# A change to a kernel

A Trainium2 kernel in raw Bass. Each change is traced through the code before it is run; then its result is given, and at the end why.

## The inputs

From the reference program:

~~~python
kernel_name = 'mk_gnn_ffn_d1_gnn_r8_21ac81'
~~~

The reference program's inputs, by name, type and shape:

~~~text
x: float32 [6250, 256]
src: int32 [206250]
dst: int32 [206250]
L0_gnn_W1: float32 [256, 256]
L0_gnn_b1: float32 [256]
L0_gnn_W2: float32 [256, 256]
L0_gnn_b2: float32 [256]
L0_ffn_Wr: float32 [256, 8]
L0_ffn_br: float32 [8]
L0_ffn_ln_g: float32 [8, 256]
L0_ffn_ln_b: float32 [8, 256]
L0_ffn_W1: float32 [8, 256, 1024]
L0_ffn_b1: float32 [8, 1024]
L0_ffn_W2: float32 [8, 1024, 256]
L0_ffn_b2: float32 [8, 256]
~~~

## The kernel

This version passes the check below. Parts that the changes do not touch are left out, as marked.

~~~python
import math
from contextlib import ExitStack
import concourse.bass as bass
from concourse import mybir
P = 128
D = 256
KF = D // P
NODES = 6250
BLOCKS = -(-NODES // P)
PAD_NODES = BLOCKS * P
ROWS = PAD_NODES + P
EDGES = 206250
# ... lines 13 to 51 left out
BANK = 512
# ... lines 53 to 60 left out
BANKS = 4
COUNT_SCALE = 0.25
STEP = 2
BANK_ITEMS = 5
SPAN = BANK_ITEMS * STEP
BANKS_ALL = NODES // SPAN
COLS = -(-BANKS_ALL // P)
# ... lines 68 to 77 left out
X_LOADS = 7
PAD_DST = 1 << 14
DENSE = 40
TAKEN = BLOCKS - DENSE
TAKE_MOST = 35
TAKE_LAST = 31
TAKES = [(g, j) for g in range(TAKEN) for j in range(TAKE_MOST if g < TAKEN - 1 else TAKE_LAST)]
TAKE_RING, TAKE_GROUP = 8, 5
TAKE_HOTS, HOT_LAG = 3, 10
ADJ_HALF, ADJ_RING = (BLOCKS + 1) // 2, 3
TAKE_GROUPS = -(-len(TAKES) // TAKE_GROUP)
TAKE_FROM, TAKE_END = 40, 505
TAKE_AT = [TAKE_FROM + i * (TAKE_END - TAKE_FROM) // len(TAKES) for i in range(len(TAKES))]
BANKS_D = DENSE * P // SPAN
COLS_D = BANKS_D // P
LAST = [(P * (b + 1) - 1) // SPAN for b in range(DENSE)]
# ... lines 94 to 99 stand in the diff
XW_LAST = XW_FIRST + (COLS - 1) * XW_EACH
LATE = BLOCKS - XW_LAST
LOW_LATER = 2
COL_BLOCKS = P * SPAN // P
PARTS = 5
ROW = D + EXPERTS
W_COLS = KF * HIDDEN
HELD = 4
W_GAP = 4
W_PLACES = EXPERTS + W_GAP
W_AT = [1 + (14 * i) // 5 for i in range(2 * EXPERTS)]
TOP_ENDS = (8, 16, 24, 28, 49)
EARLY_GROUPS = TOP_ENDS.index(EARLY) + 1
TOP_MOST = max(e - a for a, e in zip((0,) + TOP_ENDS, TOP_ENDS))
TOP_VALUE = 2048
VALUES = -(-PAD_NODES // TOP_VALUE)
# ... lines 116 to 125 left out
assert NODES % SPAN == 0 and BLOCKS % X_LOADS == 0 and P % STEP == 0 and COLS + 2 <= X_LOADS
assert KF * HIDDEN == HB * D and TOP_ENDS[-1] == BLOCKS and VALUES * LATE_TILES <= BANK
assert W_AT[-1] < BLOCKS - 4
assert GROUPS * GRP == EDGE_TILES and HTURNS * HRING == GROUPS and TURNS * U == BLOCKS
assert R % LANES == 0 and G < BANKS and ITEMS <= ADJ_ITEMS and ADJ_ITEMS <= ITEM_COLS * P and PAIR_TURNS * M == PAIRS
# ... lines 131 to 135 left out
class Kernel:
# ... lines 137 to 139 left out
    def sb(self, name, shape, dt):
        return self.ctx.enter_context(self.nc.sbuf_tensor(name, shape, dt))
    def dr(self, name, shape, dt):
        return self.nc.dram_tensor(name, shape, dt, kind="Internal").ap()
def local(nc, st, tag=""):
    def banks(name, shape, dt):
        n = -(-shape[1] // BANK) * BANK
        return st.enter_context(nc.psum_tensor(name + tag, [P, n], dt))[0:shape[0], 0:shape[1]]
# ... lines 148 to 154 left out
    st.callback(give_back)
    return lambda name, shape, dt: st.enter_context(nc.sbuf_tensor(name + tag, shape, dt)), banks, sem
# ... lines 157 to 166 left out
def build_constants(k):
# ... lines 168 to 201 left out
    k.adj_in = [k.nc.alloc_semaphore(f"adj_in{q}") for q in range(ADJ_RING)]
    k.oh_at = (k.top - SLOTS_R * (P + CELLS2) * 2) // 64 * 64
    k.ring_at = (k.top - ADJ_RING * ADJ_HALF * P * 2) // 64 * 64
    k.adj_ring = nc.alloc_sbuf_tensor_at("adj_ring", [P, ADJ_RING, ADJ_HALF * P], fp16, offset=k.ring_at)
# ... lines 206 to 211 left out
ROW_ORDER = [r for n in range(BLOCKS) for r in rows_at(n)]
ROW_PLACE = {r: i for i, r in enumerate(ROW_ORDER)}
DONE = ([a + LAG_SUM + SUM_PARTS - 1 for a in LAST]
        + [max(n for n, (g, j) in zip(TAKE_AT, TAKES) if g == t) for t in range(TAKEN)])
DONE[0] = FIRST_AT + FIRST_PARTS - 1
ENDED = sorted(range(BLOCKS), key=lambda b: (DONE[b], b < DENSE))
PLACE = {b: i for i, b in enumerate(ENDED)}
def load_adj(k, eng, m):
    b, a = m // 2, m % 2 * ADJ_HALF
    n = min(ADJ_HALF, BLOCKS - a)
    eng.dma_start(k.adj_ring[:, m % ADJ_RING, 0:n * P], k.adj[b][:, a * P:(a + n) * P]).then_inc(k.adj_in[m % ADJ_RING], 16)
class Order:
    def __init__(self, taken):
# ... lines 225 to 227 left out
        self.takes = {}
        begin = PARTS
        for g in range(BLOCKS - self.dense):
            end = PARTS * (1 + (g + 1) * (self.dense - 3) // TAKEN) + 1
            items = [i for i, (t, j) in enumerate(TAKES) if t == g]
            for i in items:
                self.takes[i] = begin + (i - items[0]) * (end + 1 - begin) // len(items)
            begin, done[self.dense + g] = end + 1, self.takes[items[-1]]
# ... lines 236 to 269 left out
def build_layer_one(k, gst):
    nc = k.nc
    own = lambda name, shape, dt: gst.enter_context(nc.sbuf_tensor(name, shape, dt))
    k.fits_flag = {}
    k.rows = [own("rows0", [P, BLOCKS, 2 * D], fp16), nc.alloc_sbuf_tensor_at("rows1", [P, BLOCKS, 2 * D], fp16, offset=k.top)]
    xs = k.rows[1][:].bitcast(fp32)
    with ExitStack() as st:
        sb, pb, sem = local(nc, st)
        pool_of = k.rows[0][:].bitcast(i32).rearrange("p b d -> p (b d)")
# ... lines 279 to 288 left out
        taken = carve(TAKEN * 2 * TAKE_MOST).rearrange("p (g j k) -> p g j k", g=TAKEN, k=2)
# ... lines 290 to 310 left out
        long = sb("m_long", [P, COLS * BANK_ITEMS + TAKEN], fp32)
        long_any = sb("m_long_any", [P, 1], fp32)
        deg = sb("m_deg", [P, COLS, BANK_ITEMS, STEP], fp32)
        node_i = sb("m_node_i", [P, SPAN], i32)
        node_h = sb("m_node_h", [P, SPAN], i32)
        node_lane = sb("m_node_lane", [P, SPAN], bf16)
        node_block = sb("m_node_block", [P, SPAN], bf16)
# ... lines 318 to 320 left out
        start_val = sb("m_start_val", [P, TAKEN], fp32)
        starts = sb("m_starts", [P, TAKEN + 1], fp32)
        take_i = sb("m_take_i", [P, TAKEN], i32)
        take_at = sb("m_take_at", [P, 2], fp32)
        take_base = sb("m_take_base", [P, TAKEN], i32)
# ... lines 326 to 337 left out
        to_lane = spare[:, 0:SPAN * P].rearrange("p (r n) -> p r n", r=SPAN)
        spare = spare[:, SPAN * P:]
        in_block = spare[:, 0:SPAN * COL_BLOCKS].rearrange("p (r b) -> p r b", r=SPAN)
        spare = spare[:, SPAN * COL_BLOCKS:]
        spread = spare[:, 0:SPAN * COLS * COL_BLOCKS].rearrange("p (r c b) -> p r c b", r=SPAN, c=COLS)
        below = oh_cell[:].rearrange("p r c -> p (r c)")[:, SLOTS_R * CELLS2 - ALL_ITEMS:]
        x_odd_at = k.oh_at + -(-2 * (2 * EDGE_TILES + 2 * COL_ITEMS) // 64) * 64
        x_odd = nc.alloc_sbuf_tensor_at("m_x_odd", [P, X_EACH, D], fp32, offset=x_odd_at)
        assert x_odd_at + X_EACH * D * 4 <= k.oh_at + 2 * (SLOTS_R * (P + CELLS2) - ALL_ITEMS)
        spare = oh_lane[:].rearrange("p r v -> p (r v)")
        junk_v, junk_a = (spare[:, n * EDGE_TILES:(n + 1) * EDGE_TILES].bitcast(bf16) for n in range(2))
        edges_h = spare[:, 2 * EDGE_TILES:2 * EDGE_TILES + 2 * COL_ITEMS].bitcast(i32).rearrange("p (j e) -> p j e", j=BANK_ITEMS)
        w = sb("m_w", [P, KF, D], fp32)
        brow = sb("m_b1", [P, D], fp32)
        x_even = sb("m_x_even", [P, TAKE_RING, D], fp32)
        x_bufs = (x_even, x_odd)
        act_in = sb("m_act_in", [P, 3, D], fp32)
        take_oh = sb("m_take_oh", [P, TAKE_HOTS * TAKE_GROUP, P], fp16)
        took = x_even[:].bitcast(fp16)
        assert nc.sbuf_base <= k.oh_at, nc.sbuf_base - k.oh_at
        ps = st.enter_context(nc.psum_tensor("mp", [P, BANKS * BANK], fp32))
        ps_o = [pb(f"mp_o{q}", [P, 2 * D], fp32) for q in range(2)]
        ps_x = [pb(f"mp_x{q}", [P, 2 * D], fp32) for q in range(2)]
        io_done, ones_done, signed_ready, below_ready, le_ready = (sem("m_" + x) for x in ("io", "ones", "signed", "below", "le_n"))
        (ids, step, heads_in, w_in, b_in, signs, tiles_ready, fine, first_ready, lanes_ready, codes_ready, t_done,
         t_copied, deg_ready, turn_ready, deg_t_done, rooted, dinv_ready, long_ready, long_done, fits_ready,
         var_ready, std_done, norm_ready, hi_done, lo_done) = (sem("m_" + x) for x in (
             "ids", "step", "heads_in", "w_in", "b_in", "signs", "tiles", "fine", "first", "lanes", "codes", "t_done",
             "t_copied", "deg", "turn", "deg_t", "rooted", "dinv", "long", "long_done", "fits", "var", "std",
             "norm", "hi", "lo"))
        (cells_ready, lane_ready, cell_ready, bank_done, emptied, looped, summed, half, agg_ready, act_ready,
         hi2_done, lo2_done, w_summed, w_ready, xw_done, xw_ready) = (sem("m_" + x) for x in (
             "cells", "lane_oh", "cell_oh", "bank", "emptied", "looped", "summed", "half", "agg", "act", "hi2", "lo2",
             "w_summed", "w_ready", "xw", "xw_ready"))
        valued, starts_sum, starts_ready, taken_in, take_ready, take_hot, take_used, rows0_out = (sem("m_" + x) for x in (
            "valued", "starts_sum", "starts", "taken_in", "take", "take_hot", "take_used", "rows0_out"))
        took_in = [sem(f"m_took{r}") for r in range(TAKE_RING)]
        xt_in = [sem(f"m_xt_in{g}") for g in range(X_LOADS)]
        x_in = [sem(f"m_x_in{g}") for g in range(X_LOADS)]
        chunk_in = [sem(f"m_chunk{c}") for c in range(COLS)]
        got = [sem(f"m_got{c}") for c in range(COLS)]
        stored = [sem(f"m_stored{q}") for q in range(2)]
        block = st.enter_context(nc.Block())
        ps_n = ps[:, 0:COLS * SPAN]
        ps_l = ps[0:1, BANK:BANK + 1]
        ps_starts = ps[:, 3 * BANK:3 * BANK + TAKEN]
        def bank(n):
            return ps[:, (n % BANKS) * BANK:(n % BANKS + 1) * BANK]
        def slot(n):
            return n % RING_BANKS * BANK_ITEMS
        def ps_late(b):
            return (ps_x[0], ps_x[1], ps_o[1])[(b - XW_LAST) % 3][:, 0:D]
        def dst_blocks(n):
            return sorted({n * SPAN // P, (n * SPAN + SPAN - 1) // P})
        def turned(b):
            g, o = b // X_EACH, b % X_EACH * P
            return xs[:, g * X_EACH:(g + 1) * X_EACH, :].rearrange("p b d -> p (b d)").rearrange(
                "p (c n) -> p c n", c=KF)[:, :, o:o + P]
        def halves(ap):
            return ap.rearrange("p (c n) -> p c n", c=KF)
        def xw_between(c):
            return range(XW_FIRST + (c - 1) * XW_EACH, XW_FIRST + c * XW_EACH)
        def at_lag(n, lag):
            return [b for b in ENDED if DONE[b] + lag == n]
        def copies(c):
            return 2 * len(FOLDS) * (c + 1) if c < COLS_D else 2 * len(FOLDS) * COLS_D + len(FOLDS)
        def ps_sum(b):
# ... lines 405 to 407 left out
        def _(sp):
# ... lines 409 to 445 left out
            def together():
                def store_rows(g):
                    n = BLOCKS // X_LOADS
                    sp.wait_ge(lo_done, last_row(g) + 1)
                    sp.dma_start(k.rows_d[0][g * n * P:(g + 1) * n * P, :].rearrange("(b p) d -> p b d", p=P),
                                 k.rows[0][:, g * n:(g + 1) * n, :]).then_inc(rows0_out, 16)
# ... lines 452 to 466 left out
                for n in range(STEPS):
# ... lines 468 to 470 left out
                    if n == BANKS_D:
                        sp.wait_ge(bank_done, BANKS_D)
# ... lines 473 to 476 left out
                    for b in at_lag(n, LAG_LOW):
                        sp.wait_ge(lo2_done, PLACE[b] + 1)
                        sp.dma_start(k.rows_d[1][b * P:(b + 1) * P, :], k.rows[1][:, b, :]).then_inc(k.rows1_out, 16)
# ... lines 480 to 485 left out
        def _(pool):
            nc.gpsimd.iota(base_i[:], pattern=[[SPAN * P, COLS], [STEP, BANK_ITEMS]], base=0, channel_multiplier=SPAN).then_inc(ids, 1)
            nc.gpsimd.iota(ints[:], pattern=[[1, P]], base=0, channel_multiplier=0).then_inc(io_done, 1)
            nc.gpsimd.iota(node_i[:], pattern=[[1, SPAN]], base=0, channel_multiplier=SPAN).then_inc(io_done, 1)
# ... lines 490 to 496 left out
            nc.gpsimd.iota(take_base[:], pattern=[[P, TAKEN]], base=DENSE * P, channel_multiplier=0).then_inc(io_done, 1)
# ... lines 498 to 510 left out
            for g in range(TAKEN):
# ... lines 512 to 514 left out
            pool.wait_ge(taken_in, 16 * TAKEN)
            def loop(b):
                pool.wait_ge(emptied, LAST[b] + 1)
                nc.gpsimd.tensor_tensor(counts[:, b % 2, b, :], counts[:, b % 2, b, :], k.self_loop[:], ALU.add).then_inc(looped, 1)
            def take(i):
# ... lines 520 to 522 left out
                pool.indirect_dma_start(out=took[:, r, :], out_offset=None, in_=k.rows_d[0],
                                        in_offset=bass.IndirectOffsetOnAxis(ap=k.take_src[:, i:i + 1], axis=0)).then_inc(took_in[r], 16)
            def together():
                takes = iter(range(len(TAKES)))
                i = next(takes)
                for n in range(STEPS):
# ... lines 529 to 535 left out
                    while i is not None and n >= (TAKE_FROM - 12 if i < TAKE_RING else TAKE_AT[i - TAKE_RING]):
                        take(i)
                        i = next(takes, None)
# ... lines 539 to 541 left out
        def _(dve):
# ... lines 543 to 577 left out
            nc.vector.memset(starts[:, TAKEN:], float(EDGES + (TAKE_MOST - TAKE_LAST) * P))
# ... lines 579 to 596 left out
            def turners():
# ... lines 598 to 600 left out
                for out, node, n in ((to_lane, node_lane, P), (in_block, node_block, COL_BLOCKS)):
                    nc.vector.tensor_tensor(out, bc(k.lane_b[:, None, 0:n], [P, SPAN, n]), bc(node[:, :, None], [P, SPAN, n]),
# ... lines 603 to 613 left out
            def begin():
                dve.wait_ge(starts_sum, 1)
                link(nc.vector.tensor_copy(starts[:, 0:TAKEN], ps_starts))
                for n, gs in enumerate((slice(0, TAKEN - 1), slice(TAKEN - 1, TAKEN))):
                    nc.vector.tensor_scalar(take_i[:, gs], starts[:, gs], take_at[:, n:n + 1], None, ALU.add).then_inc(starts_ready, 1)
                over = long[:, COLS * BANK_ITEMS:]
                link(nc.vector.tensor_tensor(over, starts[:, 1:], starts[:, 0:TAKEN], ALU.subtract))
# ... lines 621 to 656 left out
            nc.vector.tensor_scalar(k.fits[:], ps_l, 0.5, None, ALU.is_lt).then_inc(fits_ready, 1)
            dve.wait_ge(le_ready, 1)
            counted = ps_n.rearrange("p (c j t) -> p c j t", j=BANK_ITEMS, t=STEP)
# ... lines 660 to 662 left out
            shape = [P, COLS, SPAN, COL_BLOCKS]
# ... lines 664 to 666 left out
            def lows(rows):
                for r in rows:
                    dve.wait_ge(hi_done, ROW_PLACE[r] + 1)
                    src = turned(r) if r < XW_LAST else halves(ps_late(r))
                    nc.vector.scalar_tensor_tensor(halves(k.rows[0][:, r, D:2 * D]), src, scale_in[:, r:r + 1],
                                                   halves(k.rows[0][:, r, 0:D]), ALU.mult, ALU.subtract).then_inc(lo_done, 1)
            def combine(b):
                i = PLACE[b]
                q = i % 3
                dve.wait_ge(summed, i + 1)
                if i >= 3:
                    dve.wait_ge(lo2_done, i - 2)
# ... lines 679 to 686 left out
            def low_half(b):
                i = PLACE[b]
                dve.wait_ge(hi2_done, i + 1)
                nc.vector.tensor_tensor(k.rows[1][:, b, D:2 * D], act_in[:, i % 3, :], k.rows[1][:, b, 0:D],
                                        ALU.subtract).then_inc(lo2_done, 1)
            def takes():
                nc.vector.tensor_copy(k.take_src[:], taken.rearrange("p g j k -> p (g j) k")[:, 0:len(TAKES), 0]).then_inc(take_ready, 1)
                for g in range(TAKEN):
                    n = TAKE_MOST if g < TAKEN - 1 else TAKE_LAST
# ... lines 696 to 709 left out
            def together():
                dve.wait_ge(b_in, 16)
                for n in range(STEPS):
                    if n < BANKS_D:
                        if n % LANE_BANKS == 0:
                            m = min(LANE_BANKS, BANKS_D - n)
# ... lines 716 to 738 left out
                    if n == 4:
                        dve.wait_ge(taken_in, 16 * TAKEN)
                        takes()
# ... lines 742 to 752 left out
        def _(pe):
# ... lines 754 to 771 left out
            def count_below(c):
                pe.wait_ge(signed_ready, c + 1)
                pe.wait_ge(below_ready, c + 1)
                for t, src in enumerate((signed, below)):
                    per = src[:, c * COL_ITEMS:(c + 1) * COL_ITEMS].rearrange("p (w j) -> p w j", j=BANK_ITEMS)
                    for j in range(BANK_ITEMS):
                        at = c * SPAN + j * STEP + t
                        mm = nc.tensor.matmul(ps_n[:, at:at + 1], per[:, :, j], one_h[:], start=True, stop=True)
# ... lines 780 to 797 left out
            for c in range(1, COLS):
                turn(c)
                count_below(c - 1)
                if c == 4:
                    pe.wait_ge(valued, TAKEN)
                    nc.tensor.matmul(ps_starts, k.ones[:], start_val[:], start=True, stop=True).then_inc(starts_sum, 1)
            pe.wait_ge(long_ready, 1)
            nc.tensor.matmul(ps_l, long_any[:], k.ones[:, 0:1], start=True, stop=True).then_inc(long_done, 1)
# ... lines 806 to 808 left out
            for r in range(SPAN):
                mm = nc.tensor.matmul(ps_o[0][:, 0:COLS * COL_BLOCKS], to_lane[:, r, :], spread[:, r].rearrange("p c b -> p (c b)"),
                                      start=r == 0, stop=r == SPAN - 1)
# ... lines 812 to 819 left out
            def sum_part(b, part, parts):
                q = b % 2
                order = [s for s in ROW_ORDER if s != b] + [b]
                if part == 0:
                    if b >= 2:
                        pe.wait_ge(agg_ready, PLACE[b - 2] + 1)
                    pe.wait_ge(emptied, LAST[b] + 1)
                if b == 0:
                    pe.wait_ge(lo_done, ROW_PLACE[order[(part + 1) * BLOCKS // parts - 1]] + 1 if part < parts - 1 else BLOCKS)
                for i in range(part * BLOCKS // parts, (part + 1) * BLOCKS // parts):
                    s = order[i]
                    if s == b:
                        pe.wait_ge(looped, b + 1)
                    mm = nc.tensor.matmul(ps_o[q], counts[:, q, s, :], k.rows[0][:, s, :], start=i == 0, stop=i == BLOCKS - 1)
                if part == parts - 1:
                    mm.then_inc(summed, 1)
            def take(i):
                g, j = TAKES[i]
                b, r, h = DENSE + g, i % TAKE_RING, i // TAKE_GROUP
                if j == 0 and g >= 2:
                    pe.wait_ge(agg_ready, PLACE[b - 2] + 1)
# ... lines 841 to 843 left out
                nc.tensor.matmul(ps_sum(b), take_oh[:, h % TAKE_HOTS * TAKE_GROUP + i % TAKE_GROUP, :], took[:, r, :], start=j == 0,
                                 stop=False).then_inc(take_used, 1)
                if i + 1 == len(TAKES) or TAKES[i + 1][0] > g:
                    nc.tensor.matmul(ps_sum(b), k.ident_h[:], k.rows[0][:, b, :], start=False, stop=True).then_inc(summed, 1)
            def together():
                pe.wait_ge(t_copied, copies(COLS - 1))
                for n in range(max(DONE) + 1):
                    if n < BANKS_D:
                        if n % LANE_BANKS == 0:
                            pe.wait_ge(lane_ready, n // LANE_BANKS + 1)
                            pe.wait_ge(cell_ready, n // LANE_BANKS + 1)
                        if n >= BANKS:
                            pe.wait_ge(emptied, n - BANKS + 1)
                        for i in range(BANK_ITEMS):
                            mm = nc.tensor.matmul(bank(n)[:, i * CELLS2:(i + 1) * CELLS2], oh_lane[:, slot(n) + i, :],
                                                  oh_cell[:, slot(n) + i, :], start=True, stop=True)
                        mm.then_inc(bank_done, 1)
                    if n < LATE:
                        weigh_late(XW_LAST + n)
                    if FIRST_AT <= n < FIRST_AT + FIRST_PARTS:
                        sum_part(0, n - FIRST_AT, FIRST_PARTS)
                    for i, at in enumerate(TAKE_AT):
                        if at == n:
                            take(i)
                    for b in range(1, DENSE):
# ... lines 869 to 874 stand in the diff
        def _(act):
            act.wait_ge(ones_done, 1)
            nc.scalar.activation(k.held_act[:], k.ones[:, 0:1], ACT.Sign)
            act.wait_ge(cells_ready, 1)
            act.wait_ge(heads_in, 16)
            for c in range(SEEK_V, COLS):
                if c > SEEK_V:
                    act.wait_ge(signs, c - SEEK_V)
                nc.scalar.activation(junk_a, heads, ACT.Sign, bias=aim_neg[:, c, 0:1],
                                     accum_out=cnt[:, c:c + 1]).then_inc(signs, 1)
            act.wait_ge(signs, COLS - SEEK_V)
            def refine(c):
                act.wait_ge(chunk_in[c], 16)
                for j in range(FINE_V, BANK_ITEMS):
                    o = (j - FINE_V) * CHUNK
# ... lines 890 to 906 left out
            for c in range(COLS):
                beside = list(xw_between(c + 1)) if c + 1 < COLS else []
                if c == 4:
                    act.wait_ge(io_done, 8)
                    act.wait_ge(first_ready, COLS)
                    for g in range(TAKEN):
                        a, o = divmod((DENSE + g) * P, P * SPAN)
                        part, j = o // SPAN, o % SPAN // STEP
# ... lines 915 to 936 left out
            def empty(n):
                act.wait_ge(bank_done, n + 1)
                items = bank(n)[:, 0:BANK_ITEMS * CELLS2].rearrange("p (a h d) -> p h a d", a=BANK_ITEMS, d=STEP)
                first_dst = n * SPAN
                for b in dst_blocks(n):
                    q = b % 2
                    if b >= 2 and b * P >= first_dst:
                        act.wait_ge(stored[q], 16 * (b // 2))
                        act.wait_ge(summed, PLACE[b - 2] + 1)
                    lo, hi = max(b * P, first_dst), min((b + 1) * P, first_dst + SPAN)
# ... lines 947 to 949 left out
                last.then_inc(emptied, 1)
            def together():
                for n in range(STEPS):
                    if n < BANKS_D:
# ... lines 954 to 956 left out
                    for r in rows_at(n):
# ... lines 958 to 961 left out
                        nc.scalar.activation(halves(k.rows[0][:, r, 0:D]), turned(r) if r < XW_LAST else halves(ps_late(r)), ACT.Copy,
                                             scale=scale_in[:, r:r + 1]).then_inc(hi_done, 1)
                    for b in at_lag(n, LAG_HIGH):
                        act.wait_ge(act_ready, PLACE[b] + 1)
                        nc.scalar.activation(k.rows[1][:, b, 0:D], act_in[:, PLACE[b] % 3, :], ACT.Copy).then_inc(hi2_done, 1)
            act.wait_ge(fits_ready, 1)
            choose(k, nc.scalar, together)
def build_general_tables(k, gst):
    nc = k.nc
    own = lambda name, shape, dt: gst.enter_context(nc.sbuf_tensor(name, shape, dt))
# ... lines 972 to 977 left out
    with ExitStack() as st:
        sb, pb, sem = local(nc, st)
        spare = k.rows[0][:].bitcast(i32).rearrange("p b d -> p (b d)")
# ... lines 981 to 1013 left out
        ps_deg = pb("tp_deg", [P, BLOCKS], fp32)
        ps_tot = pb("tp_tot", [P, BLOCKS], fp32)
        ps_win = pb("tp_win", [ITEM_COLS, P], fp32)
        ps_t = [pb(f"tp_t{i}", [P, P], fp32) for i in range(4)]
        ps_in = pb("tp_in", [BLOCK_WINS, BLOCKS], fp32)
# ... lines 1019 to 1025 left out
        block = st.enter_context(nc.Block())
# ... lines 1027 to 1042 left out
        def _(dve):
            def apart():
# ... lines 1045 to 1127 left out
                link(nc.vector.tensor_scalar(bank_row[:], win_row[:], BANKS - 1, 9, ALU.bitwise_and, ALU.logical_shift_left))
# ... lines 1129 to 1157 left out
        def _(pool):
            def apart():
# ... lines 1160 to 1165 left out
                for c in range(ITEM_COLS):
                    if c >= 4:
                        pool.wait_ge(cell_ready, c - 3)
                    for rows, name in ((rows_s, "src"), (rows_d, "dst")):
                        pool.indirect_dma_start(
                            out=rows[:, c % 4, :], out_offset=None, in_=k.io[name].rearrange("(t e) -> t e", e=P),
# ... lines 1172 to 1174 left out
        def _(pe):
            def apart():
# ... lines 1177 to 1196 left out
                for c in range(ITEM_COLS):
                    for j, rows, ready in ((0, rows_l, lane_ready), (1, rows_c, cell_ready)):
# ... lines 1199 to 1201 left out
                        nc.tensor.transpose(ps_t[(2 * c + j) % 4][:], rows[:, c % 4, :], k.ident[:]).then_inc(t_done, 1)
            apart()
def build_general_rows(k):
    nc = k.nc
    xs = k.rows[1][:].bitcast(fp32)
    with ExitStack() as st:
        sb, pb, sem = local(nc, st)
# ... lines 1209 to 1212 left out
        block = st.enter_context(nc.Block())
# ... lines 1214 to 1219 left out
        def _(dve):
# ... lines 1221 to 1225 left out
            def apart():
# ... lines 1227 to 1232 left out
                for b in range(BLOCKS):
                    hi, lo = k.rows[0][:, b, 0:D], k.rows[0][:, b, D:2 * D]
# ... lines 1235 to 1245 left out
def build_general_adjacency(k):
    nc = k.nc
    with ExitStack() as st:
        sb, pb, sem = local(nc, st)
# ... lines 1250 to 1255 left out
        ps = st.enter_context(nc.psum_tensor("jp", [P, BANKS * BANK], fp32))
        (iota_done, cells_ready, lane_ready, cell_ready, item_done, emptied, zeroed, block_ready, zeros_set, looped, held) = (
            sem("j_" + x) for x in ("iota", "cells", "lane", "cell", "item", "emptied", "zeroed", "block", "zeros", "looped", "held"))
        stored = [sem(f"j_stored{q}") for q in range(2)]
        block = st.enter_context(nc.Block())
        def bank(j):
            return ps[:, (j % BANKS) * BANK:(j % BANKS) * BANK + CELLS]
# ... lines 1263 to 1300 left out
        def _(pe):
            regs = [nc.tensor.alloc_register(f"j_plan{m}") for m in range(max(len(b) + len(w) for _, b, w in PLAN_PARTS))]
            def items(i, q, uses, first):
                for base, places, waits in PLAN_PARTS:
                    n = len(places) + len(waits)
                    nc.tensor.load(regs[0:n], k.plan[0:1, bass.ds(i * PLAN + base, n)])
                    banks = [nc.tensor.snap(g, min_val=0, max_val=(BANKS - 1) * BANK) for g in regs[0:len(places)]]
                    begun = [nc.tensor.snap(g, min_val=1, max_val=WINS) for g in regs[len(places):n]]
                    for j, r in enumerate(places):
# ... lines 1310 to 1314 left out
                        nc.tensor.matmul(ps[:, bass.ds(banks[j], CELLS)], oh_lane[:, r, :], oh_cell[:, r, :],
# ... lines 1316 to 1320 left out
        def _(act):
            regs = [nc.scalar.alloc_register(f"j_end{m}") for m in range(BLOCK_WINS)]
            def empty(i, q, uses, first):
# ... lines 1324 to 1327 left out
                def zero(j):
                    act.wait_ge(emptied, i * BLOCK_WINS + (j + 1))
                    nc.scalar.activation(bank(j), zeros[:], ACT.Copy).then_inc(zeroed, 1)
                for j in range(BLOCK_WINS):
                    act.wait_ge(item_done, ends[j])
                    nc.scalar.activation(counts[:, q, :, j * WIN:(j + 1) * WIN],
                                         bank(j).rearrange("p (h d) -> p h d", d=WIN), ACT.Copy,
                                         scale=COUNT_SCALE).then_inc(emptied, 1)
                    if j:
                        zero(j - 1)
                zero(BLOCK_WINS - 1)
                nc.scalar.activation(k.held_act[:], k.ones[:, 0:1], ACT.Copy).then_inc(block_ready, 1)
            def apart():
                act.wait_ge(zeros_set, 1)
                for j in range(BANKS):
# ... lines 1343 to 1355 left out
def build_general_layer(k):
    nc = k.nc
    with ExitStack() as st:
        sb_, pb_, sem_ = local(nc, st)
        sb, pb = (lambda name, shape, dt: sb_("s" + name, shape, dt)), (lambda name, shape, dt: pb_("s" + name, shape, dt))
# ... lines 1361 to 1367 left out
        ps_o = [pb(f"p_o{i}", [P, 2 * D], fp32) for i in range(2)]
        ps_a = pb("p_a", [P, D], fp32)
        ps_h = pb("p_h", [P, D], fp32)
        w_in, summed, half, agg_ready, agg_t_done, agg_copied, h_done, pre_ready, act_ready, hi_done, lo_done = (
            sem("_" + s) for s in ("w_in", "summed", "half", "agg", "agg_t", "agg_copied", "h", "pre", "act", "hi", "lo"))
        adj_in = [sem(f"_adj_in{q}") for q in range(2)]
        block = st.enter_context(nc.Block())
        WEIGHTS = 32
        rows = k.rows[0]
        @block.sync
        def _(sp):
            def body():
                sp.dma_start(w[:], k.io["L0_gnn_W1"].rearrange("(c p) n -> p c n", p=P)).then_inc(w_in, 16)
                sp.dma_start(brow[:], k.io["L0_gnn_b1"][None, :].to_broadcast([P, D])).then_inc(w_in, 16)
                for b in range(BLOCKS):
# ... lines 1383 to 1385 left out
                    sp.dma_start(adj[:, q, :], k.adj[b]).then_inc(adj_in[q], 16)
            body()
        @block.tensor
        def _(pe):
            def sum_part(b, part):
                q = b % 2
                if part == 0:
                    pe.wait_ge(adj_in[q], 16 * (b // 2 + 1))
                    if b >= 2:
                        pe.wait_ge(agg_ready, b - 1)
                for s in range(part * BLOCKS // PARTS, (part + 1) * BLOCKS // PARTS):
                    mm = nc.tensor.matmul(ps_o[q], adj[:, q, s * P:(s + 1) * P], rows[:, s, :], start=s == 0,
# ... lines 1398 to 1426 left out
        def _(act):
# ... lines 1428 to 1432 left out
            def body():
                for b in range(BLOCKS):
# ... lines 1435 to 1437 left out
                    nc.scalar.activation(k.rows[1][:, b, 0:D], pre[:, q, :], ACT.Copy).then_inc(hi_done, 1)
            body()
        @block.vector
        def _(dve):
# ... lines 1442 to 1451 left out
            def body():
                dve.wait_ge(w_in, WEIGHTS)
                for b in range(BLOCKS):
# ... lines 1455 to 1462 left out
                    nc.vector.tensor_tensor(k.rows[1][:, b, D:2 * D], pre[:, q, :], k.rows[1][:, b, 0:D],
# ... lines 1464 to 1467 left out
def layer_two(k, order, shared):
    nc = k.nc
    sb_, pb_, sem_ = shared
    sb, pb = (lambda name, shape, dt: sb_("r" + name, shape, dt)), (lambda name, shape, dt: pb_("r" + name, shape, dt))
# ... lines 1472 to 1484 left out
    junk = sb("_junk", [P, EXPERTS - 2, D], fp32)
    k.took_at = nc.sbuf_base
    took = sb("_took", [P, TAKE_RING, 2 * D], fp16)
    take_oh = sb("_take_oh", [P, 2 * TAKE_GROUP, P], fp16)
    k.x2_at = nc.sbuf_base
    x2 = sb("_x2", [P, 2, D], fp32)
    xn = sb("_xn", [P, 2, D], fp32)
    k.brow_at = nc.sbuf_base
    brow = sb("_b", [P, D], fp32)
    e_oh_lane = sb("_e_oh_lane", [P, LIST_RING, 2 * EARLY_TURN, P], fp16)
    sb("_room", [P, D], fp32)
    k.small_at = nc.sbuf_base
    adj = k.adj_ring
    br = sb("_br", [P, EXPERTS], fp32)
    stats = sb("_stats", [P, 2, 6], fp32)
    mv = sb("_mv", [P, 2, 2], fp32)
    sq = sb("_sq", [P, BLOCKS, 2], fp32)
# ... lines 1502 to 1508 stand in the diff
    rest = sb("_rest", [P, TOP_MOST, EXPERTS], fp32)
    inner = sb("_inner", [P, TOP_MOST, EXPERTS], fp32)
    pick = sb("_pick", [P, TOP_MOST], fp32)
    gap = sb("_gap", [P, TOP_MOST], fp32)
    ex = sb("_ex", [P, TOP_MOST], fp32)
    gate = sb("_gate", [P, 2, TOP_MOST], fp32)
    val_i = k.logits[:].bitcast(i32).rearrange("p b e -> p (b e)")[:, 0:BLOCKS]
    assert nc.sbuf_base <= k.ring_at, nc.sbuf_base - k.ring_at
    def early(name, shape, dt):
        o = early_at[0]
        n = math.prod(shape[1:]) * (2 if dt in (fp16, bf16) else 4)
        early_at[0] = o + -(-n // 32) * 32
        assert early_at[0] <= early_end
        return nc.alloc_sbuf_tensor_at(name + k.tag, shape, dt, offset=o)
    going = early("e_going", [P, EXPERTS, EARLY], fp32)
    tot = early("e_tot", [P, EXPERTS, EARLY], fp32)
    cum = early("e_cum", [P, EXPERTS, EARLY], fp32)
    ranks = early("e_ranks", [P, EARLY, EXPERTS], fp32)
    past = going[:].rearrange("p e b -> p (e b)").rearrange("p (b e) -> p b e", e=EXPERTS)
    spread = tot[:].rearrange("p e b -> p (e b)").rearrange("p (b e) -> p b e", e=EXPERTS)
    full_i = early("e_full_i", [P, EXPERTS], i32)
    full = early("e_full", [P, EXPERTS], fp32)
    joined = early("e_joined", [P, EXPERTS], fp32)
    bounds = early("e_bounds", [P, 1 + EXPERTS], fp32)
    slot_f = early("e_slot_f", [P, 2, EARLY], fp32)
    place = early("e_slot", [P, 2, EARLY], i32)
    part_i = early("e_part_i", [P, 2, 2, EARLY], i32)
    tile_b = early("e_tile_b", [P, EARLY, 2, 2], bf16)
    lane_s = early("e_lane", [P, EARLY, 2, 2], bf16)
    tile_row = early("e_tile_row", [P, EARLY_TILES], bf16)
    oh_tile = early("e_oh_tile", [P, LIST_RING, 2 * EARLY_TURN, EARLY_TILES], fp16)
    unit_at = early("e_unit_at", [1, EARLY_PAIRS], fp32)
    te = early("e_te", [1, EARLY_PAIRS], fp32)
    le = cum[0:1].rearrange("o e b -> o (e b)")[:, 0:EARLY_PAIRS * (EXPERTS - 1)].rearrange("o (u e) -> o u e", e=EXPERTS - 1)
    found = early("e_found", [P, EARLY_VALUES, EARLY_TILES], fp32)
    total = early("e_total", [P, EARLY_TILES], fp32)
    value_base = early("e_value_base", [P, EARLY_VALUES, EARLY_TILES], fp32)
    k.banks = [pb(f"p_bank{n}", [P, BANK], fp32) for n in range(8)]
    ps_o, ps_g = k.banks[0:2], k.banks[4:6]
    ps_a, ps_h, ps_s = k.banks[2][:, 0:D], k.banks[3][:, 0:D], k.banks[6]
    ps_tot, ps_in = (ps_s[:, n * EARLY * EXPERTS:(n + 1) * EARLY * EXPERTS] for n in range(2))
    ps_s = ps_s[:, 0:(2 * KF + HB) * EXPERTS]
    ps_v = k.banks[7][:, 0:EARLY_VALUES * EARLY_TILES]
    (w_in, summed, half, agg_ready, agg_t_done, agg_copied, h_done, pre_ready, x2_ready, step,
     var_ready, root, xn_ready, logit, zero_set, zero_out) = (
        sem("_" + s) for s in ("w_in", "summed", "half", "agg", "agg_t", "agg_copied", "h", "pre", "x2",
                                "step", "var", "root", "xn", "logit", "zero_set",
                                "zero_out"))
    wr_in, eps_set = sem("_wr_in"), sem("_eps_set")
    raw_in, w_hi, w_lo, w_out, small_in, small_t, top, gap_ready, exp_done, gates_ready, gates_out = (
        sem("_" + s) for s in ("raw_in", "w_hi", "w_lo", "w_out", "small_in", "small_t", "top", "gap", "exp", "gates",
                                "gates_out"))
    base_set, both_ready, routed, pre_done, lanes_ready, hot_ready, tiles_ready, turn_done, listed = (
        sem("o_" + x) for x in ("base", "both", "s", "pre", "lanes", "hot", "tiles", "turn", "listed"))
    adj_in = k.adj_in
    took_in = [sem(f"_took_in{r}") for r in range(TAKE_RING)]
    half_used, take_hot, take_used = (sem("_" + s) for s in ("half_used", "take_hot", "take_used"))
# ... lines 1566 to 1578 left out
    rows = k.rows[1]
    free_after = [-(-(k.back_at + (i + 1) * 2 * W_COLS * 2 - k.top) // (2 * D * 2)) - 1 for i in range(2 * (EXPERTS - HELD - 1))]
    assert ADJ_HALF - 1 not in free_after and free_after[-1] < BLOCKS - 1 and k.back_at >= k.ring_at + 2 * ADJ_HALF * P * 2
    assert (2 * order.blocks[-1]) % ADJ_RING == 0
# ... lines 1583 to 1595 left out
    def halves(i):
        if i >= OUT:
            return k.w[:, expert_of(i), i % 2, 0, :], k.w[:, expert_of(i), i % 2, 1, :]
        return parts[:, 0, :], parts[:, 1, :]
    def run_pool(pool):
        nc.gpsimd.memset(zero[:], 0.0).then_inc(zero_set, 1)
        pool.wait_ge(zero_set, 1)
        pool.dma_start(k.io["out"][PAD_NODES:ROWS, :], zero[:, 0:D]).then_inc(zero_out, 16)
        pool.dma_start(k.xn_rows[PAD_NODES:ROWS, :], zero[:]).then_inc(zero_out, 16)
        def gates_of(o, n):
            a, e = begins[n], TOP_ENDS[n]
            pool.wait_ge(gates_ready, rank(o, n) + 1)
            with nc.allow_non_contiguous_dma(reason="eight gates per token"):
                pool.dma_start(k.xn_rows[a * P:e * P, D:ROW].rearrange("(b p) g -> p b g", p=P),
                               k.logits[:, a:e, :]).then_inc(gates_out if n < EARLY_GROUPS else late_gates, 16)
        def take(i):
# ... lines 1612 to 1618 stand in the diff
                                    in_offset=bass.IndirectOffsetOnAxis(ap=k.take_src[:, i:i + 1], axis=0)).then_inc(took_in[r], 16)
        def list_constants():
            pool.wait_ge(w_out, 16 * OUT)
            nc.gpsimd.tensor_copy(tile_row[:], k.lane_f[:, 0:EARLY_TILES])
            nc.gpsimd.tensor_scalar(unit_at[:], k.lane_f[0:1, 0:EARLY_PAIRS], float(PAIR), None, ALU.mult)
            nc.gpsimd.memset(bounds[:, 0:1], 0.0)
            nc.gpsimd.memset(joined[:], 1.0)
            nc.gpsimd.memset(going[:, :, 1:], 1.0)
            nc.gpsimd.memset(going[:, :, 0:1], 0.0)
            for g in range(EARLY_VALUES):
                nc.gpsimd.memset(value_base[:, g, :], float(TOP_VALUE * g)).then_inc(base_set, 1)
        pool.wait_ge(eps_set, 1)
        def program(o):
            for slot in range(o.end):
                if slot == list_at(o) - 8:
                    list_constants()
                for i in o.takes:
                    if slot == (0 if i < TAKE_RING else o.takes[i - TAKE_RING] + 1):
# ... lines 1637 to 1640 left out
        program(order)
        two.gates_of_last = lambda: gates_of(order, EARLY_GROUPS)
        pool.wait_ge(zero_out, 32)
        pool.wait_ge(gates_out, 16 * EARLY_GROUPS)
    def run_sp(sp):
# ... lines 1646 to 1659 left out
        def next_adj(o, m):
            if m < ADJ_RING and o.takes:
# ... lines 1662 to 1682 left out
                    load_half(HELD, 0)
                if slot == hots_at(o, EARLY_TURNS) + 5:
                    sp.wait_ge(listed, 1)
                    load_half(HELD, 1)
                for i in range(BLOCKS):
                    if slot == (0 if i < 2 else o.product[i - 2] + 3):
                        load_x(i)
        program(order)
        sp.wait_ge(summed, BLOCKS - 1)
        for rows_free, e, m in ((1, 5, 0), (2, 5, 1), (3, 6, 0), (5, 7, 0), (5, 6, 1), (6, 7, 1)):
            sp.wait_ge(row_free, rows_free)
            load_half(e, m)
        sp.wait_ge(summed, BLOCKS)
        sp.dma_start(k.b2[:], k.io["L0_ffn_b2"][None, :, :].to_broadcast([P, EXPERTS, D])).then_inc(b2_in, 16)
    def run_pe(pe):
        def sum_part(o, b, part):
# ... lines 1699 to 1704 stand in the diff
                mm = nc.tensor.matmul(ps_o[b % 2], adj[:, m % ADJ_RING, at:at + P], rows[:, s, :], start=s == 0,
                                      stop=s == BLOCKS - 1)
                if s == ADJ_HALF - 1:
                    mm.then_inc(half_used, 1)
                elif b == o.blocks[-1] and s in free_after:
                    mm.then_inc(row_free, 1)
            if part == PARTS - 1:
                mm.then_inc(summed, 1)
        def take(o, i):
            g, j = TAKES[i]
            b, r, h = o.dense + g, i % TAKE_RING, i // TAKE_GROUP
            if j == 0 and g >= 2:
                pe.wait_ge(agg_ready, o.place[b - 2] + 1)
            if i % TAKE_GROUP == 0:
                pe.wait_ge(take_hot, h + 1)
            pe.wait_ge(took_in[r], 16 * (i // TAKE_RING + 1))
            nc.tensor.matmul(ps_sum(o, b), take_oh[:, h % 2 * TAKE_GROUP + i % TAKE_GROUP, :], took[:, r, :], start=j == 0,
                             stop=False).then_inc(take_used, 1)
            if i + 1 == len(TAKES) or TAKES[i + 1][0] > g:
                nc.tensor.matmul(ps_sum(o, b), k.ident_h[:], rows[:, b, :], start=False, stop=True).then_inc(summed, 1)
# ... lines 1725 to 1763 left out
        def program(o):
            for slot in range(o.done[-1] + 1):
# ... lines 1766 to 1768 left out
                for i in o.takes:
                    if o.takes[i] == slot:
# ... lines 1771 to 1782 left out
        program(order)
        two.turn_last, two.product_last = (lambda: turn_over(BLOCKS - 1)), (lambda: product(BLOCKS - 1))
    def run_act(act):
# ... lines 1786 to 1851 left out
        program(order)
    def run_dve(dve):
# ... lines 1854 to 1870 left out
                dve.wait_ge(take_used, (h - 1) * TAKE_GROUP)
            t = h % 2 * TAKE_GROUP
            pairs = [P, m, P // 2, 2]
            nc.vector.tensor_tensor(take_oh[:, t:t + m].rearrange("p r (v t) -> p r v t", t=2),
                                    bc(k.lane_b[:].rearrange("p (v t) -> p v t", t=2)[:, None, :, :], pairs),
                                    bc(k.take_lane[:, a:a + m, :][:, :, None, :], pairs), ALU.is_equal).then_inc(take_hot, 1)
        def norm(o, i):
            b, q = o.blocks[i], i % 2
            nc.vector.bn_stats(stats[:, q, :], x2[:, q, :]).then_inc(step, 1)
            dve.wait_ge(step, i * STEPS + 1)
            nc.vector.bn_aggr(mv[:, q, :], stats[:, q, :]).then_inc(var_ready, 1)
            dve.wait_ge(root, i + 1)
            nc.vector.reciprocal(rec[:, b, :], sq[:, b, :]).then_inc(step, 1)
            dve.wait_ge(step, i * STEPS + 2)
            nc.vector.tensor_scalar(xn[:, q, :], x2[:, q, :], mv[:, q, 0:1], rec[:, b, 1:2], ALU.subtract,
                                    ALU.mult).then_inc(xn_ready, 1)
# ... lines 1887 to 1892 stand in the diff
            for e in experts:
                out = junk[:, e, :] if e < EXPERTS - 2 else pre[:, e % 2, :]
                dot = nc.vector.scalar_tensor_tensor(out, xn[:, i % 2, :], 1.0, wr[:, e, :], ALU.mult, ALU.mult,
                                                     accum_out=k.logits[:, o.blocks[i], e:e + 1])
            if experts[-1] == EXPERTS - 1:
                dot.then_inc(logit, 1)
        def low_weights(i):
            hi, lo = halves(i)
            dve.wait_ge(w_hi, i + 1)
            nc.vector.scalar_tensor_tensor(lo, raw[:], SCALE, hi, ALU.mult, ALU.subtract).then_inc(w_lo, 1)
        def first_choice(o, n):
            a, e = begins[n], TOP_ENDS[n]
            m, bs = e - a, slice(a, e)
            full = [P, m, EXPERTS]
            dve.wait_ge(logit, last_of(o, n) + 1)
            link(nc.vector.tensor_tensor(ratio[:, 0:m], sq[:, bs, 1], rec[:, bs, 0], ALU.mult))
# ... lines 1909 to 2015 left out
        def program(o):
# ... lines 2017 to 2037 left out
            for slot in range(o.done[-1] + 1):
# ... lines 2039 to 2043 left out
                for h, a, m in take_groups():
                    if o.takes and slot == (0 if h < 2 else o.takes[a - TAKE_GROUP - 1] + 1):
# ... lines 2046 to 2084 left out
        program(order)
# ... lines 2086 to 2091 left out
def experts_part(k, o, two, shared):
    nc = k.nc
    SPLITS = ((0, 0), (0, 1), (1, 0))
    HBANKS = HB * PAIR // BANK
    PER_BANK = HB // HBANKS
    YR = 4
    sb, pb, sem = shared
# ... lines 2099 to 2102 left out
    xg = placed("f_xg", [P, 2 * M, ROW], fp32, k.took_at)
    stage_at = k.took_at + 2 * M * ROW * 4
    stage = placed("f_stage", [P, 2 * M], i32, stage_at)
    to = placed("f_to", [P, 2 * M], i32, stage_at + 32)
# ... lines 2107 to 2115 left out
    ps_xs, ps_l = k.banks[6], k.banks[7]
    ps_x = [ps_xs[:, s * D:(s + 1) * D] for s in range(2)]
    ps_rank = ps_l[:, 0:BLOCKS * EXPERTS]
    ps_v = ps_l[:, 0:VALUES * LATE_TILES]
# ... lines 2120 to 2163 left out
    ps_h = [k.banks[b] for b in (4, 5, 0, 1)]
    ps_y = [k.banks[b][:, 0:D] for b in (2, 3)]
# ... lines 2166 to 2203 left out
    def run_pool(pool):
# ... lines 2205 to 2207 left out
        def gathers(m, rows=k.xn_rows):
            for i in (2 * m, 2 * m + 1):
                pool.indirect_dma_start(
                    out=xg[:, i, :], out_offset=None, in_=rows,
# ... lines 2212 to 2261 left out
        if o.takes:
# ... lines 2263 to 2726 left out
        for i in range(SINGLES):
            m = i % M
            if m == 0:
                ex = experts(nc.vector, regs, PAIR_TURNS + i // M)
            if i < SINGLES - 1:
                split_single(i + 1, ex[m + 2])
            halves_single(i)
            if i == 0:
                result(PAIR_TURNS - 1, M - 1, ex[0], True)
            else:
                result_single(i - 1, ex[m])
        result_single(SINGLES - 1, ex[(SINGLES - 1) % M + 1])
    ffn.pool, ffn.pe, ffn.act, ffn.dve = run_pool, run_pe, run_act, run_dve
    return ffn
def build(nc, io):
    with ExitStack() as ctx:
        k = Kernel(nc, ctx, io)
        k.regs = {}
        build_constants(k)
        with ExitStack() as gst:
            build_layer_one(k, gst)
            rows_offset = nc.sbuf_base
        flag = nc.alloc_registers("fits_all")
        nc.regs_load(flag, k.fits[0:1, 0:1])
        k.xn_rows = k.dr("xn_rows", [ROWS, ROW], fp32)
        k.w_parts = k.dr("w_parts", [EXPERTS - HELD, P, 4 * W_COLS], fp16)
        with nc.If(nc.snap(flag, min_val=0, max_val=1) > 0):
            build_rest(k, Order(True))
        with nc.Else():
            with ExitStack() as gst:
                k.rows[0] = gst.enter_context(nc.sbuf_tensor("rows0_general", [P, BLOCKS, 2 * D], fp16))
                assert nc.sbuf_base == rows_offset
                with ExitStack() as ust:
                    build_general_tables(k, ust)
                    build_general_rows(k)
                    build_general_adjacency(k)
                build_general_layer(k)
            build_rest(k, Order(False))
def build_rest(k, o):
    nc = k.nc
    k.tag = "" if o.takes else "_general"
    with ExitStack() as kst:
        kst.enter_context(nc.sbuf_tensor("w_held" + k.tag, [P, HELD, 4 * W_COLS], fp16))
        at = nc.sbuf_base - HELD * 4 * W_COLS * 2
        k.w = nc.alloc_sbuf_tensor_at("w" + k.tag, [P, W_PLACES, 2, 2, W_COLS], fp16, offset=at)
        k.b2 = nc.alloc_sbuf_tensor_at("b2" + k.tag, [P, EXPERTS, D], fp32, offset=k.ring_at)
        k.late_at = k.ring_at + EXPERTS * D * 4
# ... lines 2774 to 2776 left out
        with ExitStack() as st:
            shared = local(nc, st, k.tag)
            two = layer_two(k, o, shared)
            ffn = experts_part(k, o, two, shared)
            block = st.enter_context(nc.Block())
# ... lines 2782 to 2825 left out
~~~

## The check

Each version is built for the chip and then run in the instruction-level simulator with its race detector on. The run must end, and the outputs must be finite and agree with the reference within bounds. A version can fail by a data race, a semaphore race, a deadlock, NaN or inf, wrong values, a read of memory that it has not written, or a refusal by the build. The simulator fills memory that was never written with NaN and refuses most reads of bytes that still belong to an earlier tile.

## Change 1, to the kernel above

~~~diff
--- before.py
+++ after.py
@@ -94,6 +94,7 @@
 FIRST_AT, FIRST_PARTS = 14, 6
 assert FIRST_AT > LAST[0] + 1 and FIRST_AT + FIRST_PARTS < LAST[1] + BANKS
 LAG_SUM, SUM_PARTS = 2, 10
+BEGUN = 18
 LAG_COMBINE, LAG_HIGH, LAG_LOW = 12, 15, 28
 X_EACH, X_RING = BLOCKS // X_LOADS, 2
 XW_FIRST, XW_EACH = 17, 4
@@ -869,6 +870,13 @@
                         part = n - LAST[b] - LAG_SUM
                         if 0 <= part < SUM_PARTS:
                             sum_part(b, part, SUM_PARTS)
+                begin_next()
+            def begin_next():
+                pe.wait_ge(k.adj_in[0], 16)
+                pe.wait_ge(emptied, BANKS_D)
+                pe.wait_ge(lo2_done, max(PLACE[s] for s in range(BEGUN)) + 1)
+                for s in range(BEGUN):
+                    nc.tensor.matmul(ps[:, 0:BANK], k.adj_ring[:, 0, s * P:(s + 1) * P], k.rows[1][:, s, :], start=s == 0, stop=False)
             pe.wait_ge(fits_ready, 1)
             choose(k, nc.tensor, together)
         @block.scalar
@@ -1502,7 +1510,7 @@
     rec = sb("_rec", [P, BLOCKS, 2], fp32)
     ratio = sb("_ratio", [P, TOP_MOST], fp32)
     eps2 = sb("_eps2", [P, 1], fp32)
-    zero = took[:].rearrange("p r d -> p (r d)")[:, 0:2 * ROW].bitcast(fp32)
+    zero = junk[:].rearrange("p e d -> p (e d)")[:, 0:ROW]
     gb_rows, b1_rows = (k.w[0:n, 0, 0, h, 0:2 * P].bitcast(fp32) for h, n in enumerate((2 * EXPERTS * KF, EXPERTS * HB)))
     back = sb("_back", [P, EXPERTS], fp32)
     best = sb("_best", [P, 2, TOP_MOST], fp32)
@@ -1612,7 +1620,6 @@
             r = i % TAKE_RING
             if i == 0:
                 pool.wait_ge(k.rows1_out, 16 * BLOCKS)
-                pool.wait_ge(zero_out, 32)
             if i >= TAKE_RING:
                 pool.wait_ge(take_used, i - TAKE_RING + 1)
             pool.indirect_dma_start(out=took[:, r, :], out_offset=None, in_=k.rows_d[1],
@@ -1699,6 +1706,8 @@
             if part == 0 and b >= 2:
                 pe.wait_ge(agg_ready, o.place[b - 2] + 1)
             for s in range(part * BLOCKS // PARTS, (part + 1) * BLOCKS // PARTS):
+                if o.takes and b == 0 and s < BEGUN:
+                    continue
                 m, at = 2 * b + s // ADJ_HALF, s % ADJ_HALF * P
                 if at == 0:
                     pe.wait_ge(adj_in[m % ADJ_RING], 16 * (m // ADJ_RING + 1))
@@ -1887,6 +1896,7 @@
         def logits(o, i, experts=range(EXPERTS)):
             dve.wait_ge(xn_ready, i + 1)
             if i == 0:
+                dve.wait_ge(zero_out, 32)
                 dve.wait_ge(wr_in, 32)
             else:
                 dve.wait_ge(logit, i)
~~~

### Trace

1. The diff, hunk by hunk.
   - `BEGUN = 18` is a new constant.
   - `begin_next()` runs at the end of layer one's PE `together()`. It has three waits, then 18 matmuls into `ps[:, 0:BANK]` from `k.adj_ring` slot 0 and `k.rows[1]`.
   - `zero` moves from a view of `took` to a view of `junk`.
   - The Pool `take(0)` loses `pool.wait_ge(zero_out, 32)`.
   - Layer two's `sum_part` skips `s < BEGUN` for `b == 0` when `o.takes`.
   - DVE `logits` with `i == 0` gains `dve.wait_ge(zero_out, 32)`.

2. Sizes. BLOCKS = ceil(6250/128) = 49, ADJ_HALF = 25, BANKS_D = 40·128/10 = 512, BANK = 512 fp32 = 2 KiB. Each new matmul has a `[128,128]` fp16 stationary operand and a `[128,512]` fp16 moving operand. Its output is one full bank of fp32, which fits the one-bank limit. Slices s = 0..17 lie at columns 0..2303 of slot 0, which holds 25·128 = 3200.

3. Who fills `adj_ring` slot 0 before `begin_next`? `load_adj(k, eng, 0)` gives b = 0, a = 0 and increments `adj_in[0]` by 16. Layer two has `if m < ADJ_RING and o.takes:` in `next_adj`, and its unchanged reader waits 16·(m//3+1), so m = 0 must come from the first layer. SP there has `if n == BANKS_D: sp.wait_ge(bank_done, BANKS_D)`, which fits the ring's overlap with the one-hots; the load call itself is left out. The next user of slot 0 is m = 3, after `half_used`, which PE raises later at s = 24. Only one increment can therefore meet the wait for 16, and 16 is the full DMA count.

4. Are the 18 rows complete? `low_half` runs on DVE with i = PLACE[b], waits `hi2_done` i+1, writes the low half and raises `lo2_done`. ACT raises `hi2_done` after writing the high half. Both go through blocks in ENDED order, and both queues are strict FIFO. The wait `max(PLACE[s] for s in range(BEGUN)) + 1` thus covers every s < 18, both halves. Sample: if the largest place were 20, value 21 means places 0..20 are finished.

5. Is bank 0 of `ps` free? `bank(n)` uses n % 4, so its last use of bank 0 is n = 508. `empty(n)` on ACT raises `emptied` once per bank, and `emptied >= 512` covers 508..511. `ps_n`, `ps_l` and `ps_starts` are used before the loop. Dense sums use `ps_o`, and late weights use `ps_x` and `ps_o[1]`. `ps_sum` is left out. Its takes run at steps 40..504, while all four banks of `ps` are cycling and `ps_o` holds the dense sums, so only `ps_x` is left for them. No other engine touches bank 0 afterwards.

6. Can the three waits hang PE? PE enters `begin_next` after n = max(DONE) = 511+2+9 = 522, having raised every `summed` and `bank_done`. ACT, DVE and SP then need nothing more from PE to finish `emptied`, `lo2_done` and the load. No printed line waits on the new matmuls, so there is no cycle.

7. Is `ps[:, 0:BANK]` physically layer two's `ps_o[0]`? Layer one allocates `mp` (4 banks), two `mp_o` and two `mp_x`: 8 banks, with `mp` first. Layer two allocates `p_bank0..7`, also all 8, and `ps_o = k.banks[0:2]`. Both sets fill the whole PSUM in order, each scope having been released, so `mp`'s first bank and `p_bank0` are both bank 0.

8. Does the partial sum survive? s = 0 has start=True, which clears the bits and overwrites. s = 1..17 accumulate, and the bits stay set. The Trainium skill's PSUM page says nothing resets data or bits within a process, and only TensorE instructions change the bits. Between the layers the printed code loads a register flag and branches; no PSUM instruction appears. The accumulate does come under a new tensor name, which raises the question of a stale-owner read. The bytes were written by PE and nothing rewrites them. How the check treats the rename is not shown by any line, so this remains a small risk.

9. Layer two, b = 0, five parts. Part 0 covers s = 0..8, all skipped. Part 1 covers 9..18, and only 18 runs, with start=False, adding onto the kept sum. Parts 2, 3 and 4 run 19..28, 29..38 and 39..48, with stop at 48. Part 0 leaves `mm` unset, but it is used only at s == 24, at `free_after` for the last block, and in part 4, each after an assignment. The skipped `at == 0` wait for m = 0 was taken by PE in `begin_next`. At s = 25 the wait on `adj_in[1]` still runs. `half_used` at s = 24 is still raised, after all slot 0 readers in PE's order, since matmuls complete in program order.

10. Could another layer-two matmul clear bank 0 first? The small weight transposes have `ps_s` = bank 6, products `ps_a`, `ps_h` banks 2 and 3, and ranks bank 7. Takes start at slot `begin = PARTS` = 5. Block 0's five parts precede them if block 0 leads; the adjacency order starts at m = 0 with its half already loaded. Some PE lines are left out, but no printed one writes bank 0 earlier.

11. The other branch: with `o.takes` empty the skip is off. `begin_next` sits inside `together`, which `choose` guards with fits. Both agree with `k.fits` picking `Order(True)`.

12. `zero` in `junk`: EXPERTS is 8 by "eight gates per token", so junk has 6·256 = 1536 fp32 columns and ROW = 264 fits. Pool memsets it, waits `zero_set`, then issues two DMAs totalling 32 on `zero_out`. The printed writer of `junk` is `logits`; its first call waits 32, and DVE order covers the later ones. Pool issues these DMAs before `pool.wait_ge(eps_set, 1)`, so DVE cannot block them.

13. Removed wait: `take(0)` writes `took`, which no longer holds `zero`. The remaining `rows1_out` wait covers its source. Pool's final `pool.wait_ge(zero_out, 32)` stays, so the DMAs are finished before the later phase reuses that space. Suspicion closed.

14. Weighing: no fault was found. The riskiest new access is the accumulation at s = 18 into a bank begun in the previous scope. The matching allocation order with all 8 banks taken, and `start=s == 0` being false there, close it as far as the lines show. The forecast is a pass, with doubt left for the PSUM rename and hidden lines.

Verdict before the run: it passes the check (chance of passing: 80 in 100).

### Result

The version read memory that it had not written, or went out of bounds.

~~~text
RuntimeError: Attempt to read data for psum tensor rp_bank0 (id: 6) accessed memory that's potentially conflicting with
  - mp (line 359, 
~~~

## Trying a fix

Step 8 found it. `rp_bank0` (id 6) is layer two's `p_bank0`, accumulated into from s = 18; `mp`, "line 359", is layer one's `ps`, which `begin_next` wrote. The message is cut there. The repair keeps one `mp` allocation alive for both layers.

~~~diff
--- before.py
+++ after.py
@@ -357,5 +357,5 @@
         took = x_even[:].bitcast(fp16)
         assert nc.sbuf_base <= k.oh_at, nc.sbuf_base - k.oh_at
-        ps = st.enter_context(nc.psum_tensor("mp", [P, BANKS * BANK], fp32))
+        ps = k.sums
         ps_o = [pb(f"mp_o{q}", [P, 2 * D], fp32) for q in range(2)]
         ps_x = [pb(f"mp_x{q}", [P, 2 * D], fp32) for q in range(2)]
@@ -1552,5 +1552,7 @@
     total = early("e_total", [P, EARLY_TILES], fp32)
     value_base = early("e_value_base", [P, EARLY_VALUES, EARLY_TILES], fp32)
-    k.banks = [pb(f"p_bank{n}", [P, BANK], fp32) for n in range(8)]
+    kept = BANKS if order.takes else 0
+    k.banks = ([k.sums[:, n * BANK:(n + 1) * BANK] for n in range(kept)]
+               + [pb(f"p_bank{n}", [P, BANK], fp32) for n in range(kept, 8)])
     ps_o, ps_g = k.banks[0:2], k.banks[4:6]
     ps_a, ps_h, ps_s = k.banks[2][:, 0:D], k.banks[3][:, 0:D], k.banks[6]
@@ -2754,4 +2756,6 @@
         k.regs = {}
         build_constants(k)
+        kept = ExitStack()
+        k.sums = kept.enter_context(nc.psum_tensor("mp", [P, BANKS * BANK], fp32))
         with ExitStack() as gst:
             build_layer_one(k, gst)
@@ -2763,4 +2767,5 @@
         with nc.If(nc.snap(flag, min_val=0, max_val=1) > 0):
             build_rest(k, Order(True))
+            kept.close()
         with nc.Else():
             with ExitStack() as gst:
~~~

Layer two's block 0 now accumulates and is read under `mp`, the tensor that began the sum, so the refusal has no second owner. The bank total stays 4 + 4 = 8 in the fitting branch, and `mp` is released before the general branch takes its own 8. Left-out lines may allocate PSUM after layer two's scope, or a later fault may have been hidden; both weigh less than the cured one. Chance of passing: 80 in 100.

The patched version passed the check.

The run confirms that block 0's carried sum is accepted once both layers use `k.sums`; it does not test the patch on a chip, where it was not run. One live allocation removes the ownership conflict, but the matmuls and, by the allocation order, the addresses stay the same, so the patch only quiets the check. The whole change is kept. The repair's "alive for both layers" holds only in the `order.takes` branch; the general branch allocates eight banks of its own.

## Why change 1 failed

The check refuses most reads of bytes that still belong to an earlier tile, and a matmul with `start` false adds to its destination where the bits are set, as they are here, so it reads it. Before the change, layer two's first write to the bank was s = 0 with `start` true, which overwrites: the new tensor owned its bytes before anything read them. Skipping s = 0 to 17 took that first write away.

On a chip the failing version would likely have worked (not run). The PSUM page says the bits belong to physical PSUM and tensors aliasing a bank share them, and that data and bits persist. With eight banks in both scopes the address appears the same, and no printed instruction touches the bank between. Only the checker objects.

The trace in hindsight. Step 8 reached the place and let it go: "How the check treats the rename is not shown by any line, so this remains a small risk." The check itself states the rule. That the bytes were written by PE answers the chip, not that rule. Step 7 had already paired `mp` with `p_bank0`; missing was to count an adding matmul as a read under layer two's name. Step 14 then closed it by the matching addresses and by `start` being false at s = 18, and these two together make the conflict.

Step 5's inference that takes use `ps_x` goes by elimination: the body of `ps_sum` is left out, and the printed lines show that the cycling `ps` and dense `ps_o` are busy, which of layer one's eight banks leaves `ps_x`. Its range 40..504 is one too long: with 311 takes the last entry of `TAKE_AT` is 40 + 310 · 465 // 311 = 503, which does not change the outcome. Step 10's "if block 0 leads" was left conditional. Step 9's sums are right: part 1 covers s = 9..18 and only 18 runs.

To carry over. When an accumulation is carried from one allocation scope to another, check that start and continuation name the same live PSUM tensor: under this checker a matmul that adds is a read, and equal addresses are not enough.
